# Directed graph convolutions and multi-head attention over a batch of graphs

A Trainium2 kernel in raw Bass, and a series of changes to it. Each change is traced through the code, then its result is given.

The kernel runs `digcn_layer` and `mha_layer` over a batch of graphs of 256 nodes and 384 features; `for_graphs` unrolls the first and last graph and loops over the rest two at a time. The sync engine issues the DMAs, the tensor engine does the matmuls and transposes into PSUM, ScalarE does normalisation and exponentials, VectorE does statistics, splits and score reductions, and GpSimd does powers, masks and folds. Projection operands are split into a high and a low `F32R` part, and `split_terms` names the three products of them that are summed. Buffers are fixed SBUF and PSUM tensors, some doubled by graph parity, and `neg_scores` is a ring of eight head slots. Within a layer, ordering between engines, and between dependent steps on one engine, comes from semaphores, most of whose counts grow by a fixed amount per graph.

## The inputs

The reference program's inputs, by name, type and shape:

~~~text
x: float32 [32, 256, 384]
adj: float32 [32, 256, 256]
L0_gnn_W_left: float32 [384, 384]
L0_gnn_b_left: float32 [384]
L0_gnn_W_self: float32 [384, 384]
L0_gnn_b_self: float32 [384]
L0_gnn_W_right: float32 [384, 384]
L0_gnn_b_right: float32 [384]
L0_gnn_gamma: float32 [384]
L0_gnn_beta: float32 [384]
L1_gnn_Wq: float32 [384, 384]
L1_gnn_bq: float32 [384]
L1_gnn_Wk: float32 [384, 384]
L1_gnn_bk: float32 [384]
L1_gnn_Wv: float32 [384, 384]
L1_gnn_bv: float32 [384]
L1_gnn_beta: float32 []
L2_gnn_Wq: float32 [384, 384]
L2_gnn_Wk: float32 [384, 384]
L2_gnn_Wv: float32 [384, 384]
L2_gnn_bv: float32 [384]
L2_gnn_Wo: float32 [384, 384]
L2_gnn_bo: float32 [384]
L3_gnn_Wl: float32 [2, 384, 384]
L3_gnn_bl: float32 [2, 384]
L3_gnn_Ws: float32 [2, 384, 384]
L3_gnn_bs: float32 [2, 384]
L3_gnn_Wr: float32 [2, 384, 384]
L3_gnn_br: float32 [2, 384]
L3_gnn_ln_w: float32 [2, 384]
L3_gnn_ln_b: float32 [2, 384]
~~~

## The kernel

This version passes the check below. Parts that the changes do not touch are left out, as marked.

~~~python
from contextlib import ExitStack
import concourse.bass as bass
from concourse import mybir
F32 = mybir.dt.float32
F32R = mybir.dt.float32r
ACT = mybir.ActivationFunctionType
ALU = mybir.AluOpType
AX = mybir.AxisListType.X
P = 128
NODES = 256
D = 384
HEADS = 12
HD = D // HEADS
RT = NODES // P
CT = D // P
PER_TILE = P // HD
LN_EPS_PRE = 1e-5
LN_EPS_GNN = 1e-12
MASKED = -9.0e15
LARGE = 3.0e38
def wait(eng, sem, value):
    if isinstance(value, int) and value <= 0:
        return
    eng.wait_ge(sem, value)
def wait_apart(eng, once, value):
    eng.wait_ge(once, value)
def rows(dram, b):
    return dram[bass.ds(b, 1)].rearrange("a (t p) n -> p (a t) n", p=P)
def chunks(dram):
    return dram.rearrange("(c p) n -> p c n", p=P)
def spread(vector):
    return vector.partition_broadcast(P)
def for_graphs(eng, graphs, body):
    assert graphs % 2 == 0 and graphs >= 4
    body(0, 0, True, False)
    with eng.Fori(0, graphs // 2 - 1) as turn:
        body(turn * 2 + 1, 1, False, False)
        body(turn * 2 + 2, 0, False, False)
    body(graphs - 1, 1, False, True)
def release(nc, sems):
    nc.clear_and_free_semaphores(sems)
    nc.all_engine_barrier()
def split_terms(hi, lo):
    return ((hi[0], hi[1]), (hi[0], lo[1]), (lo[0], hi[1]))
def make_constants(nc, pool, ident, upper, lower, made):
    pool.memset(ident[:], 0.0).then_inc(made, 1)
    pool.wait_ge(made, 1)
    pool.affine_select(out=ident[:], in_=ident[:], compare_op=ALU.not_equal, fill=1.0, base=0,
                       pattern=[[-1, P]], channel_multiplier=1).then_inc(made, 1)
    if upper is None:
        return 2
    pool.memset(upper[:], 1.0).then_inc(made, 1)
    pool.memset(lower[:], 1.0).then_inc(made, 1)
    pool.wait_ge(made, 4)
    pool.affine_select(out=upper[:], in_=upper[:], compare_op=ALU.is_gt, fill=0.0, base=0,
                       pattern=[[0, RT], [-1, P]], channel_multiplier=1).then_inc(made, 1)
    pool.affine_select(out=lower[:], in_=lower[:], compare_op=ALU.is_gt, fill=0.0, base=0,
                       pattern=[[0, RT], [1, P]], channel_multiplier=-1).then_inc(made, 1)
    return 6
def digcn_layer(nc, tag, graphs, src, adj, weights, biases, gamma, beta, residual, dst, norm):
    scale = float(D) ** -0.5
    with ExitStack() as ctx:
        def sb(name, shape, dt=F32):
            return ctx.enter_context(nc.sbuf_tensor(f"{tag}_{name}", shape, dt))
        def ps(name, shape):
            return ctx.enter_context(nc.psum_tensor(f"{tag}_{name}", shape, F32))
        sems = []
        ctx.callback(lambda: release(nc, sems))
        def sem(name):
            sems.append(nc.alloc_semaphore(f"{tag}_{name}"))
            return sems[-1]
        ident = sb("ident", [P, P])
        upper = sb("upper", [P, RT, P])
        lower = sb("lower", [P, RT, P])
        w_raw = sb("w_raw", [P, 3, CT, D])
        w_hi = sb("w_hi", [P, 3, CT, D], F32R)
        w_lo = sb("w_lo", [P, 3, CT, D], F32R)
        bias = sb("bias", [P, 3, D])
        gamma_sb = sb("gamma", [P, D])
        beta_sb = sb("beta", [P, D])
        x_sb = sb("x", [P, RT, D])
        h_sb = sb("h", [P, RT, D])
        ht_hi = sb("ht_hi", [P, CT, NODES], F32R)
        ht_lo = sb("ht_lo", [P, CT, NODES], F32R)
        adj_sb = sb("adj", [P, RT, NODES])
        exp_sb = sb("exp", [P, RT, NODES])
        delta = sb("delta", [P, RT, NODES])
# ... lines 88 to 91 left out
        proj = sb("proj", [P, 3, RT, D])
        ctx_sb = sb("ctx", [P, RT, D])
        normed = sb("normed", [P, RT, D])
        scaled = sb("scaled", [P, RT, D])
        res_sb = sb("res", [P, RT, D])
        out_sb = sb("out", [P, RT, D])
        pre_stats = sb("pre_stats", [P, RT, 6])
        pre_mv = sb("pre_mv", [P, RT, 2])
        pre_var = sb("pre_var", [P, RT])
        pre_rstd = sb("pre_rstd", [P, RT])
        pre_shift = sb("pre_shift", [P, RT])
        minus_half = sb("minus_half", [P, RT])
        neg_max = sb("neg_max", [P, RT])
        row_max = sb("row_max", [P, RT])
        exp_sum = sb("exp_sum", [P, RT])
        delta_sum = sb("delta_sum", [P, RT])
        diag = sb("diag", [P, RT])
        denom = sb("denom", [P, RT])
        inv = sb("inv", [P, RT])
        post_stats = sb("post_stats", [P, RT, 6])
        post_mv = sb("post_mv", [P, RT, 2])
        post_sq = sb("post_sq", [P, RT])
        post_full = sb("post_full", [P, RT])
        post_var = sb("post_var", [P, RT])
        post_pow = sb("post_pow", [P, RT])
# ... lines 117 to 161 left out
        def _(sp):
            def load_front(b):
                if norm:
                    wait(sp, h_ready, 2 * b)
                    sp.dma_start(x_sb[:], rows(src, b)).then_inc(x_loaded, 16)
                else:
                    wait(sp, ht_ready, 2 * b)
                    sp.dma_start(h_sb[:], rows(src, b)).then_inc(h_ready, 16)
            def load_adj(b):
                wait(sp, delta_made, 2 * b)
                sp.dma_start(adj_sb[:], rows(adj, b)).then_inc(adj_loaded, 16)
            def load_res(b):
                wait(sp, out_made, b)
                sp.dma_start(res_sb[:], rows(residual, b)).then_inc(res_loaded, 16)
            def store(b):
                sp.wait_ge(out_made, b + 1)
                sp.dma_start(rows(dst, b), out_sb[:]).then_inc(stored, 16)
            load_front(0)
            for m in range(3):
                sp.dma_start(w_raw[:, m], chunks(weights[m])).then_inc(w_loaded, 16)
            load_adj(0)
            for m in range(3):
                sp.dma_start(bias[:, m], spread(biases[m])).then_inc(vec_loaded, 16)
            sp.dma_start(gamma_sb[:], spread(gamma)).then_inc(vec_loaded, 16)
            sp.dma_start(beta_sb[:], spread(beta)).then_inc(vec_loaded, 16)
            load_front(1)
            if residual is not None:
# ... lines 189 to 204 left out
        def _(pool):
            made = make_constants(nc, pool, ident, upper, lower, consts_made)
            assert made == n_consts
            pool.memset(minus_half[:], -0.5).then_inc(half_made, 1)
            pool.wait_ge(half_made, 1)
            pool.wait_ge(vec_loaded, 16 * 5)
            def pre_power(b):
                if norm:
                    pool.wait_ge(pre_steps, 5 * b + 4)
                    pool.tensor_tensor(pre_rstd[:], pre_var[:], minus_half[:], ALU.pow).then_inc(pre_pow, 1)
            def post_power(b):
                pool.wait_ge(post_steps, 9 * b + 7)
                pool.tensor_tensor(post_pow[:], post_var[:], minus_half[:], ALU.pow).then_inc(post_pow_made, 1)
            def affine(b):
                g = gamma_sb[:].unsqueeze(1).to_broadcast([P, RT, D])
                a = beta_sb[:].unsqueeze(1).to_broadcast([P, RT, D])
                pool.wait_ge(normed_made, 2 * b + 2)
                pool.tensor_tensor(scaled[:], normed[:], g, ALU.mult).then_inc(gamma_done, 1)
                pool.wait_ge(gamma_done, b + 1)
                wait(pool, out_made, b)
                pool.tensor_tensor(scaled[:], scaled[:], a, ALU.add).then_inc(beta_done, 1)
            def graph(b, parity, first, last):
                if not first:
                    post_power(b - 1)
                if not last:
                    pre_power(b + 1)
                if not first:
                    affine(b - 1)
# ... lines 233 to 237 left out
        def _(act):
            for m in range(3):
                act.wait_ge(w_loaded, 48)
                nc.scalar.copy(w_hi[:, m], w_raw[:, m]).then_inc(w_hi_made, 1)
            def normalise(b):
                if norm:
                    act.wait_ge(pre_steps, 5 * b + 5)
                    wait(act, ht_ready, 2 * b)
                    for t in range(RT):
                        nc.scalar.activation(h_sb[:, t], x_sb[:, t], ACT.Relu, bias=pre_shift[:, t:t + 1],
                                             scale=pre_rstd[:, t:t + 1]).then_inc(h_ready, 1)
            def split_ht(b):
                for n, (c0, c1) in enumerate(((0, 2), (2, 3))):
                    act.wait_ge(ht_ready, 2 * b + n + 1)
                    nc.scalar.copy(ht_hi[:, c0:c1], ht_ps[n][:, 0:c1 - c0]).then_inc(ht_hi_made, 1)
            def exponentials(b):
                act.wait_ge(max_steps, 2 * b + 2)
                wait(act, inv_steps, 2 * b)
                for t in range(RT):
                    nc.scalar.activation(exp_sb[:, t], u_ps[:, t], ACT.Exp, bias=neg_max[:, t:t + 1], scale=scale,
                                         accum_out=exp_sum[:, t:t + 1]).then_inc(exp_made, 1)
            def post_normalise(b):
                act.wait_ge(post_steps, 9 * b + 9)
                wait(act, gamma_done, b)
                for t in range(RT):
                    nc.scalar.activation(normed[:, t], ctx_sb[:, t], ACT.Identity, bias=post_shift[:, t:t + 1],
                                         scale=post_scale[:, t:t + 1]).then_inc(normed_made, 1)
            def graph(b, parity, first, last):
                exponentials(b)
                if not last:
                    normalise(b + 1)
                if not first:
                    post_normalise(b - 1)
                if not last:
                    split_ht(b + 1)
# ... lines 273 to 277 left out
        def _(dve):
            for m in range(3):
                dve.wait_ge(w_hi_made, m + 1)
                nc.vector.tensor_tensor(w_lo[:, m], w_raw[:, m], w_hi[:, m].bitcast(F32),
                                        ALU.subtract).then_inc(w_split, 1)
            dve.wait_ge(vec_loaded, 16 * 5)
            dve.wait_ge(consts_made, n_consts)
            def pre_norm(b):
                if not norm:
                    return
                dve.wait_ge(x_loaded, 16 * b + 16)
                for t in range(RT):
                    last_stats = nc.vector.bn_stats(pre_stats[:, t], x_sb[:, t])
                last_stats.then_inc(pre_steps, 1)
                dve.wait_ge(pre_steps, 5 * b + 1)
                wait(dve, h_ready, 2 * b)
                wait_apart(dve, vec_loaded, 16 * 5)
                for t in range(RT):
                    nc.vector.bn_aggr(pre_mv[:, t], pre_stats[:, t]).then_inc(pre_steps, 1)
                dve.wait_ge(pre_steps, 5 * b + 3)
                nc.vector.tensor_scalar(pre_var[:], pre_mv[:, :, 1], LN_EPS_PRE, None, ALU.add).then_inc(pre_steps, 1)
            def pre_norm_end(b):
                if not norm:
                    return
                dve.wait_ge(pre_pow, b + 1)
                nc.vector.scalar_tensor_tensor(out=pre_shift[:], in0=pre_mv[:, :, 0], scalar=-1.0, in1=pre_rstd[:],
                                               op0=ALU.mult, op1=ALU.mult).then_inc(pre_steps, 1)
            def split_ht(b):
                for n, (c0, c1) in enumerate(((0, 2), (2, 3))):
                    dve.wait_ge(ht_hi_made, 2 * b + n + 1)
                    nc.vector.tensor_tensor(ht_lo[:, c0:c1], ht_ps[n][:, 0:c1 - c0], ht_hi[:, c0:c1].bitcast(F32),
                                            ALU.subtract).then_inc(ht_split, 1)
            def maxima(b):
                dve.wait_ge(u_ready, b + 1)
                nc.vector.tensor_reduce(row_max[:], u_ps[:], AX, ALU.max).then_inc(max_steps, 1)
                dve.wait_ge(max_steps, 2 * b + 1)
                nc.vector.tensor_scalar(neg_max[:], row_max[:], -scale, None, ALU.mult).then_inc(max_steps, 1)
            def add_self(b):
                for t in range(RT):
                    dve.wait_ge(ctx_ready, 2 * b + t + 1)
                    nc.vector.scalar_tensor_tensor(out=ctx_sb[:, t], in0=proj[:, 1, t], scalar=diag[:, t:t + 1],
                                                   in1=ctx_ps[t][:, 0:D], op0=ALU.mult,
                                                   op1=ALU.add).then_inc(ctx_made, 1)
                dve.wait_ge(ctx_made, 2 * b + 2)
                for t in range(RT):
                    nc.vector.bn_stats(post_stats[:, t], ctx_sb[:, t]).then_inc(post_steps, 1)
                dve.wait_ge(post_steps, 9 * b + 2)
                wait_apart(dve, vec_loaded, 16 * 5)
                for t in range(RT):
                    nc.vector.bn_aggr(post_mv[:, t], post_stats[:, t]).then_inc(post_steps, 1)
                dve.wait_ge(post_steps, 9 * b + 4)
                nc.vector.tensor_tensor(post_sq[:], post_mv[:, :, 1], inv[:], ALU.mult).then_inc(post_steps, 1)
                dve.wait_ge(post_steps, 9 * b + 5)
                nc.vector.tensor_tensor(post_full[:], post_sq[:], inv[:], ALU.mult).then_inc(post_steps, 1)
                dve.wait_ge(post_steps, 9 * b + 6)
                nc.vector.tensor_scalar(post_var[:], post_full[:], LN_EPS_GNN, None, ALU.add).then_inc(post_steps, 1)
            def add_self_end(b):
                dve.wait_ge(post_pow_made, b + 1)
                nc.vector.tensor_tensor(post_scale[:], post_pow[:], inv[:], ALU.mult).then_inc(post_steps, 1)
                dve.wait_ge(post_steps, 9 * b + 8)
                nc.vector.scalar_tensor_tensor(out=post_shift[:], in0=post_mv[:, :, 0], scalar=-1.0,
                                               in1=post_scale[:], op0=ALU.mult, op1=ALU.mult).then_inc(post_steps, 1)
            def weigh(b):
                dve.wait_ge(adj_loaded, 16 * b + 16)
                for t in range(RT):
                    dve.wait_ge(exp_made, 2 * b + t + 1)
                    nc.vector.tensor_tensor_reduce(delta[:, t], exp_sb[:, t], adj_sb[:, t], 1.0, 0.0, ALU.mult,
                                                   ALU.add, delta_sum[:, t:t + 1]).then_inc(delta_made, 1)
                dve.wait_ge(delta_made, 2 * b + 2)
                for t in range(RT):
                    nc.vector.tensor_tensor_reduce(diag_junk[:, t], delta[:, t, t * P:(t + 1) * P], ident[:], 1.0, 0.0,
                                                   ALU.mult, ALU.add, diag[:, t:t + 1]).then_inc(diag_made, 1)
                nc.vector.scalar_tensor_tensor(out=denom[:], in0=exp_sum[:], scalar=1e-10, in1=delta_sum[:],
                                               op0=ALU.mult, op1=ALU.add).then_inc(inv_steps, 1)
                dve.wait_ge(inv_steps, 2 * b + 1)
                nc.vector.reciprocal(inv[:], denom[:]).then_inc(inv_steps, 1)
            def store_proj(b, n):
                m, t = n // RT, n % RT
                dve.wait_ge(proj_ready, 6 * b + n + 1)
                nc.vector.tensor_tensor(proj[:, m, t], proj_ps[n % 2][:, 0:D], bias[:, m],
                                        ALU.add).then_inc(proj_stored, 1)
            def store_dt(b):
                dve.wait_ge(dt_ready, b + 1)
                nc.vector.tensor_tensor(left_t[:], dt_ps[:, 0:2], upper[:], ALU.mult).then_inc(dt_stored, 1)
                nc.vector.tensor_tensor(right_t[:], dt_ps[:, 0:2], lower[:], ALU.mult).then_inc(dt_stored, 1)
                nc.vector.tensor_copy(off_t[:], dt_ps[:, 2:4]).then_inc(dt_stored, 1)
            def finish(b):
                dve.wait_ge(beta_done, b + 1)
                wait(dve, stored, 16 * b)
                if residual is None:
                    nc.vector.tensor_scalar(out_sb[:], scaled[:], 0.0, None, ALU.max).then_inc(out_made, 1)
                else:
                    dve.wait_ge(res_loaded, 16 * b + 16)
                    nc.vector.scalar_tensor_tensor(out=out_sb[:], in0=scaled[:], scalar=0.0, in1=res_sb[:],
                                                   op0=ALU.max, op1=ALU.add).then_inc(out_made, 1)
# ... lines 373 to 400 left out
        def _(pe):
            pe.wait_ge(consts_made, n_consts)
            def transpose_h(b):
                pe.wait_ge(h_ready, h_per * (b + 1))
                for c in range(CT):
                    for t in range(RT):
                        done = nc.tensor.transpose(ht_ps[c // 2][:, c % 2, t * P:(t + 1) * P],
                                                   h_sb[:, t, c * P:(c + 1) * P], ident[:])
                    if c > 0:
                        done.then_inc(ht_ready, 1)
# ... lines 411 to 431 left out
            def transpose_delta(b):
                pe.wait_ge(delta_made, 2 * b + 2)
                wait(pe, dt_stored, 3 * b)
                for n, (j, i) in enumerate(((0, 0), (1, 1), (1, 0), (0, 1))):
                    done = nc.tensor.transpose(dt_ps[:, n], delta[:, i, j * P:(j + 1) * P], ident[:])
                done.then_inc(dt_ready, 1)
# ... lines 438 to 447 left out
            transpose_h(0)
            pe.wait_ge(w_split, 3)
            def graph(b, parity, first, last):
                scores(b)
                project(b)
                transpose_delta(b)
                if not last:
                    transpose_h(b + 1)
                attend(b)
            for_graphs(pe, graphs, graph)
def mha_layer(nc, tag, graphs, src, adj, weights, qk_bias, v_bias, beta, w_out, out_bias, scale, dst):
    masked = beta is not None
    mats = 3 if w_out is None else 4
    groups = HEADS // PER_TILE
    with ExitStack() as ctx:
        def sb(name, shape, dt=F32):
            return ctx.enter_context(nc.sbuf_tensor(f"{tag}_{name}", shape, dt))
        def ps(name, shape):
            return ctx.enter_context(nc.psum_tensor(f"{tag}_{name}", shape, F32))
        sems = []
        ctx.callback(lambda: release(nc, sems))
        def sem(name):
            sems.append(nc.alloc_semaphore(f"{tag}_{name}"))
            return sems[-1]
        ident = sb("ident", [P, P])
        w_hi = sb("w_hi", [P, mats, CT, D], F32R)
        w_lo = sb("w_lo", [P, mats, CT, D], F32R)
        w_raw = sb("w_raw", [P, CT, D])
        qk_bias_sb = sb("qk_bias", [P, 2, CT])
        v_bias_sb = sb("v_bias", [P, D])
        beta_raw = sb("beta_raw", [P, 1])
        beta_sb = sb("beta", [P, 1])
        out_bias_sb = sb("out_bias", [P, D])
        x_sb = sb("x", [P, RT, D])
        h_sb = sb("h", [P, RT, D])
        ht_hi = sb("ht_hi", [P, CT, NODES], F32R)
# ... lines 484 to 486 left out
        v_sb = [sb(f"v{n}", [P, RT, D]) for n in range(2)]
        adj_sb = sb("adj", [P, RT, NODES])
        adj_mask = sb("adj_mask", [P, RT, NODES])
        adj_beta = sb("adj_beta", [P, RT, NODES])
        sbias = [sb(f"sbias{n}", [P, RT, NODES]) for n in range(2)]
        neg_scores = sb("neg_scores", [P, 2 * PER_TILE, RT, NODES])
# ... lines 493 to 495 left out
        exp_sum = [sb(f"exp_sum{n}", [P, HEADS, RT]) for n in range(2)]
        inv = sb("inv", [P, HEADS, RT])
        att_t = sb("att_t", [P, CT, NODES])
        att = sb("att", [P, RT, D])
        res_sb = sb("res", [P, RT, D])
        out_sb = sb("out", [P, RT, D])
        stats = sb("stats", [P, RT, 6])
        mv = sb("mv", [P, RT, 2])
        var = sb("var", [P, RT])
        rstd = sb("rstd", [P, RT])
        shift = sb("shift", [P, RT])
        minus_half = sb("minus_half", [P, RT])
        if not masked:
            fold = [sb(f"fold{n}", [P, PER_TILE * RT, NODES >> (n + 1)]) for n in range(7)]
            neg_sum = [sb(f"neg_sum{n}", [P, HEADS, RT, 1]) for n in range(2)]
            sum_counts = sb("sum_counts", [P, HEADS, RT])
            keep = sb("keep", [P, HEADS, RT])
            inv_sum = sb("inv_sum", [P, HEADS, RT])
            att_t_hi = sb("att_t_hi", [P, CT, NODES], F32R)
            att_t_lo = sb("att_t_lo", [P, CT, NODES], F32R)
            res_bias = sb("res_bias", [P, RT, D])
        s_ps = [ps(f"s_ps{n}", [P, RT, NODES]) for n in range(2)]
        t_ps = [ps(f"t_ps{n}", [P, RT, NODES]) for n in range(2)]
        o_ps = ps("o_ps", [P, 512])
        c_ps = ps("c_ps", [P, 512])
        f_ps = [ps(f"f_ps{n}", [P, 512]) for n in range(2)]
        ident_made = sem("ident_made")
        half_made = sem("half_made")
        w_loaded = sem("w_loaded")
        vec_loaded = sem("vec_loaded")
        w_hi_made = sem("w_hi_made")
        w_split = sem("w_split")
# ... lines 528 to 572 left out
        def ahead(b, parity, s):
            return (b, parity, s) if s < HEADS else (b + 1, 1 - parity, s - HEADS)
        def feature(s):
            place, chunk = s // CT, s % CT
            return chunk * P + place * HD
        def ring(parity, s):
            return (parity + s // PER_TILE) % 2 * PER_TILE + s % PER_TILE
        @block.sync
        def _(sp):
            def load_x(b):
                wait(sp, h_ready, 2 * b)
                sp.dma_start(x_sb[:], rows(src, b)).then_inc(x_loaded, 16)
            def load_adj(b):
                wait(sp, sbias_made, b)
                sp.dma_start(adj_sb[:], rows(adj, b)).then_inc(adj_loaded, 16)
            def load_res(b):
                wait(sp, out_made if masked else res_bias_made, b)
                sp.dma_start(res_sb[:], rows(src, b)).then_inc(res_loaded, 16)
            def stack(b, parity):
                sp.wait_ge(qk_split, 6 * b + 6)
                wait_apart(sp, w_loaded, 16)
                wait(sp, scores_ready, HEADS * (b - 1))
                for place in range(PER_TILE):
                    rows_of = parts[HD * place:HD * (place + 1)]
                    for n, part, which in ((0, slice(0, 3, 2), slice(0, 2)),
                                           (1, slice(0, 1), slice(0, 1)),
                                           (1, slice(3, 4), slice(1, 2)),
                                           (2, slice(1, 2), slice(0, 1)),
                                           (2, slice(2, 3), slice(1, 2))):
                        sp.dma_start(stacks[parity][HD * n:HD * (n + 1), place, :, which].bitcast(F32),
                                     rows_of[:, :, part].bitcast(F32)).then_inc(stacked[place], 16)
            def store(b):
                sp.wait_ge(out_made, out_per * b + out_per)
                sp.dma_start(rows(dst, b), out_sb[:]).then_inc(stored, 16)
            load_x(0)
            for m in range(mats):
                wait(sp, w_split, m)
                sp.dma_start(w_raw[:], chunks(w_out if m == 3 else weights[m])).then_inc(w_loaded, 16)
                if m == 0:
                    load_adj(0)
                    sp.dma_start(v_bias_sb[:], spread(v_bias)).then_inc(vec_loaded, 16)
                    if masked:
                        for n in range(2):
                            sp.dma_start(qk_bias_sb[:, n], qk_bias[n]).then_inc(vec_loaded, 16)
                        sp.dma_start(beta_raw[:], spread(beta)).then_inc(vec_loaded, 16)
                    else:
                        sp.dma_start(out_bias_sb[:], spread(out_bias)).then_inc(vec_loaded, 16)
            load_x(1)
            load_adj(1)
# ... lines 622 to 637 left out
            sp.wait_ge(stored, 16 * graphs)
        @block.gpsimd
        def _(pool):
            make_constants(nc, pool, ident, None, None, ident_made)
            pool.memset(minus_half[:], -0.5).then_inc(half_made, 1)
            pool.wait_ge(half_made, 1)
            def power(b):
                pool.wait_ge(stat_steps, 5 * b + 4)
                pool.tensor_tensor(rstd[:], var[:], minus_half[:], ALU.pow).then_inc(pow_made, 1)
            def make_sbias(b, parity):
                pool.wait_ge(adj_loaded, 16 * b + 16)
                wait(pool, sbias_made, b)
                wait_apart(pool, half_made, 1)
                pool.tensor_scalar(adj_mask[:], adj_sb[:], 0.0, MASKED / scale, ALU.is_le,
                                   ALU.mult).then_inc(mask_steps, 1)
                pool.tensor_scalar(adj_beta[:], adj_sb[:], beta_sb[:, 0:1], None, ALU.mult).then_inc(mask_steps, 1)
                pool.wait_ge(mask_steps, 2 * b + 2)
                wait(pool, scores_read, 2 * HEADS * (b - 1))
                pool.tensor_tensor(sbias[parity][:], adj_mask[:], adj_beta[:], ALU.add).then_inc(sbias_made, 1)
            def fold_scores(b, parity, g):
                at = ring(parity, g * PER_TILE)
                pool.wait_ge(scores_read, 2 * HEADS * b + 2 * PER_TILE * (g + 1))
                wait(pool, keep_steps, 3 * (b - 1))
                values = neg_scores[:, at:at + PER_TILE].rearrange("p h t n -> p (h t) n")
                for n in range(folds):
                    width = NODES >> (n + 1)
                    wait(pool, fold_steps, folds * groups * b + folds * g + n)
                    to = (fold[n][:] if n < folds - 1 else neg_sum[parity][:, g * PER_TILE:(g + 1) * PER_TILE]
                          .rearrange("p h t n -> p (h t) n"))
                    pool.tensor_tensor(to, values[:, :, 0:width], values[:, :, width:2 * width],
                                       ALU.add).then_inc(fold_steps, 1)
                    values = to
            def add_out_bias(b):
                pool.wait_ge(res_loaded, 16 * b + 16)
                wait(pool, out_made, out_per * b)
                pool.tensor_tensor(res_bias[:], res_sb[:], out_bias_sb[:].unsqueeze(1).to_broadcast([P, RT, D]),
                                   ALU.add).then_inc(res_bias_made, 1)
            def add_res(b):
                pool.wait_ge(att_made, 2 * b + 2)
                pool.wait_ge(res_loaded, 16 * b + 16)
                wait(pool, stored, 16 * b)
                pool.tensor_tensor(out_sb[:], att[:], res_sb[:], ALU.add).then_inc(out_made, 1)
# ... lines 680 to 683 left out
            else:
                pool.wait_ge(vec_loaded, 16 * vectors)
            def graph(b, parity, first, last):
                if not last:
# ... lines 688 to 705 left out
        def _(act):
            for m in range(mats):
                act.wait_ge(w_loaded, 16 * (m + 1))
                nc.scalar.copy(w_hi[:, m], w_raw[:]).then_inc(w_hi_made, 1)
            act.wait_ge(vec_loaded, 16 * vectors)
            def normalise(b):
                act.wait_ge(stat_steps, 5 * b + 5)
                wait(act, ht_ready, 2 * b)
                for t in range(RT):
                    nc.scalar.activation(h_sb[:, t], x_sb[:, t], ACT.Relu, bias=shift[:, t:t + 1],
                                         scale=rstd[:, t:t + 1]).then_inc(h_ready, 1)
            def split_ht(b):
                for n, (c0, c1) in enumerate(((0, 2), (2, 3))):
                    act.wait_ge(ht_ready, 2 * b + n + 1)
                    nc.scalar.copy(ht_hi[:, c0:c1].rearrange("p c n -> p (c n)"),
                                   f_ps[n][:, 0:(c1 - c0) * NODES]).then_inc(ht_hi_made, 1)
# ... lines 722 to 742 left out
            def store_pt(b, parity, s):
                act.wait_ge(pt_ready, HEADS * b + s + 1)
                wait(act, mixed, groups * b + s // PER_TILE - 1)
                nc.scalar.copy(probs_t[:, ring(parity, s)], t_ps[s % 2][:]).then_inc(pt_stored_act, 1)
            def store_mix(b, g):
                act.wait_ge(mixed, groups * b + g + 1)
                wait(act, c_ready, 2 * b)
                nc.scalar.copy(att_t[:, g], o_ps[:, 0:NODES]).then_inc(mix_stored, 1)
            def split_att(b):
                wait(act, y_ready, 2 * b)
                for n, (c0, c1) in enumerate(((0, 2), (2, 3))):
                    act.wait_ge(at_ready, 2 * b + n + 1)
                    nc.scalar.copy(att_t_hi[:, c0:c1].rearrange("p c n -> p (c n)"),
                                   f_ps[n][:, 0:(c1 - c0) * NODES]).then_inc(at_hi_made, 1)
# ... lines 757 to 784 left out
        def _(dve):
            if masked:
                dve.wait_ge(vec_loaded, 16 * vectors)
                nc.vector.tensor_scalar(beta_sb[:], beta_raw[:], 1.0 / scale, None, ALU.mult).then_inc(beta_scaled, 1)
            for m in range(mats):
                dve.wait_ge(w_hi_made, m + 1)
                nc.vector.tensor_tensor(w_lo[:, m], w_raw[:], w_hi[:, m].bitcast(F32),
                                        ALU.subtract).then_inc(w_split, 1)
            dve.wait_ge(vec_loaded, 16 * vectors)
            def norm_start(b):
                dve.wait_ge(x_loaded, 16 * b + 16)
                for t in range(RT):
                    last_stats = nc.vector.bn_stats(stats[:, t], x_sb[:, t])
                last_stats.then_inc(stat_steps, 1)
                dve.wait_ge(stat_steps, 5 * b + 1)
                wait(dve, h_ready, 2 * b)
                wait_apart(dve, w_split, mats)
                for t in range(RT):
                    nc.vector.bn_aggr(mv[:, t], stats[:, t]).then_inc(stat_steps, 1)
                dve.wait_ge(stat_steps, 5 * b + 3)
                nc.vector.tensor_scalar(var[:], mv[:, :, 1], LN_EPS_PRE, None, ALU.add).then_inc(stat_steps, 1)
            def norm_end(b):
                dve.wait_ge(pow_made, b + 1)
                nc.vector.scalar_tensor_tensor(out=shift[:], in0=mv[:, :, 0], scalar=-1.0, in1=rstd[:],
                                               op0=ALU.mult, op1=ALU.mult).then_inc(stat_steps, 1)
            def split_ht(b):
                for n, (c0, c1) in enumerate(((0, 2), (2, 3))):
                    dve.wait_ge(ht_hi_made, 2 * b + n + 1)
                    nc.vector.tensor_tensor(ht_lo[:, c0:c1].rearrange("p c n -> p (c n)"),
                                            f_ps[n][:, 0:(c1 - c0) * NODES],
                                            ht_hi[:, c0:c1].rearrange("p c n -> p (c n)").bitcast(F32),
                                            ALU.subtract).then_inc(ht_split, 1)
            def split_qk(b, t):
                for n in range(2):
                    dve.wait_ge(qk_hi_made, 6 * b + 2 * t + n + 1)
                    to, bank, high = parts[:, t, 2 * n + 1], f_ps[n][:, 0:NODES], parts[:, t, 2 * n].bitcast(F32)
                    if masked:
                        nc.vector.scalar_tensor_tensor(out=to, in0=bank, scalar=qk_bias_sb[:, n, t:t + 1], in1=high,
                                                       op0=ALU.add, op1=ALU.subtract).then_inc(qk_split, 1)
                    else:
                        nc.vector.tensor_tensor(to, bank, high, ALU.subtract).then_inc(qk_split, 1)
            def store_v(b, parity):
                wait(dve, mixed, groups * (b - 1))
                for t in range(RT):
                    dve.wait_ge(v_ready, 2 * b + t + 1)
                    nc.vector.tensor_tensor(v_sb[parity][:, t], f_ps[t][:, 0:D], v_bias_sb[:],
                                            ALU.add).then_inc(v_stored, 1)
            def make_sbias(b, parity):
                dve.wait_ge(adj_loaded, 16 * b + 16)
                nc.vector.tensor_scalar(sbias[parity][:], adj_sb[:], 1.0 / scale, None, ALU.mult).then_inc(sbias_made, 1)
            def read_scores(b, parity, s):
                if s == 0:
                    dve.wait_ge(sbias_made, b + 1)
                wait(dve, exp_made, 2 * (HEADS * b + s - 7))
                if not masked and s % PER_TILE == 0:
                    wait(dve, fold_steps, folds * (groups * b + s // PER_TILE - 1))
                dve.wait_ge(scores_ready, HEADS * b + s + 1)
                wait_apart(dve, w_split, mats)
                for t in range(RT):
                    nc.vector.tensor_tensor_reduce(neg_scores[:, ring(parity, s), t], s_ps[s % 2][:, t],
                                                   sbias[parity][:, t], -scale, LARGE, ALU.add, ALU.min,
                                                   neg_max[parity][:, s, t:t + 1]).then_inc(scores_read, 1)
            def store_pt(b, parity, s):
                dve.wait_ge(pt_ready, HEADS * b + s + 1)
                wait(dve, mixed, groups * b + s // PER_TILE - 1)
                nc.vector.tensor_copy(probs_t[:, ring(parity, s)], t_ps[s % 2][:]).then_inc(pt_stored_dve, 1)
            def invert_sums(b, parity):
                dve.wait_ge(exp_made, 2 * HEADS * (b + 1))
                if masked:
                    nc.vector.reciprocal(inv[:], exp_sum[parity][:]).then_inc(inv_made, 1)
                    return
                dve.wait_ge(fold_steps, folds * groups * (b + 1))
                nc.vector.tensor_scalar(sum_counts[:], neg_sum[parity][:, :, :, 0], 0.0, None,
                                        ALU.not_equal).then_inc(keep_steps, 1)
                nc.vector.reciprocal(inv_sum[:], exp_sum[parity][:]).then_inc(keep_steps, 1)
# ... lines 860 to 862 left out
                dve.wait_ge(keep_steps, 3 * b + 3)
                nc.vector.tensor_tensor(inv[:], keep[:], inv_sum[:], ALU.mult).then_inc(inv_made, 1)
            def store_att(b, t):
                if t == 0:
# ... lines 867 to 872 left out
                nc.vector.tensor_tensor(
                    att[:, t].rearrange("p (c j d) -> p j c d", c=CT, d=HD),
                    c_ps[:, 0:D].rearrange("p (j c d) -> p j c d", j=PER_TILE, d=HD),
                    inv[:, :, t].rearrange("p (j c) -> p j c", c=CT).unsqueeze(3).to_broadcast([P, PER_TILE, CT, HD]),
                    ALU.mult).then_inc(att_made, 1)
            def split_att(b):
                for n, (c0, c1) in enumerate(((0, 2), (2, 3))):
                    dve.wait_ge(at_hi_made, 2 * b + n + 1)
                    nc.vector.tensor_tensor(att_t_lo[:, c0:c1].rearrange("p c n -> p (c n)"),
                                            f_ps[n][:, 0:(c1 - c0) * NODES],
                                            att_t_hi[:, c0:c1].rearrange("p c n -> p (c n)").bitcast(F32),
                                            ALU.subtract).then_inc(at_split, 1)
            def finish(b, t):
                if t == 0:
                    dve.wait_ge(res_bias_made, b + 1)
                    wait(dve, stored, 16 * b)
                dve.wait_ge(y_ready, 2 * b + t + 1)
                nc.vector.tensor_tensor(out_sb[:, t], c_ps[:, 0:D], res_bias[:, t], ALU.add).then_inc(out_made, 1)
# ... lines 891 to 929 left out
            for t in range(RT):
                store_att(graphs - 1, t)
            if not masked:
                split_att(graphs - 1)
                for t in range(RT):
                    finish(graphs - 1, t)
        @block.tensor
        def _(pe):
            pe.wait_ge(ident_made, 2)
            def transpose_h(b):
                pe.wait_ge(h_ready, 2 * b + 2)
                if not masked:
                    wait(pe, at_split, 2 * (b - 2))
                for c in range(CT):
                    for t in range(RT):
                        done = nc.tensor.transpose(f_ps[c // 2][:, (c % 2 * RT + t) * P:(c % 2 * RT + t + 1) * P],
                                                   h_sb[:, t, c * P:(c + 1) * P], ident[:])
                    if c > 0:
                        done.then_inc(ht_ready, 1)
            def project_qk(b, c_out):
                if c_out == 0:
                    pe.wait_ge(ht_split, 2 * b + 2)
                for n in range(2):
                    wait(pe, qk_split, 6 * b + 2 * (c_out - 1) + n + 1 if c_out else 0)
                    for k, (left, right) in enumerate(split_terms((w_hi, ht_hi), (w_lo, ht_lo))):
                        for c in range(CT):
# ... lines 956 to 959 left out
            def project_v(b):
                for t in range(RT):
                    pe.wait_ge(qk_split, 6 * b + 5 + t)
                    for k, (left, right) in enumerate(split_terms((ht_hi, w_hi), (ht_lo, w_lo))):
                        for c in range(CT):
                            done = nc.tensor.matmul(f_ps[t][:, 0:D], left[:, c, t * P:(t + 1) * P], right[:, 2, c],
                                                    start=(k == 0 and c == 0), stop=(k == 2 and c == CT - 1))
                    done.then_inc(v_ready, 1)
            def make_scores(b, parity, s):
# ... lines 969 to 973 left out
                for t in range(RT):
                    done = nc.tensor.matmul(s_ps[s % 2][:, t], stack[0:joined, place, chunk, 0, t * P:(t + 1) * P],
                                            stack[0:joined, place, chunk, 1], start=True, stop=True)
                done.then_inc(scores_ready, 1)
            def transpose_probs(b, s):
                pe.wait_ge(exp_made, 2 * (HEADS * b + s + 1))
# ... lines 980 to 1017 left out
            def project_out(b, t):
                if t == 0:
                    pe.wait_ge(at_split, 2 * b + 2)
                wait(pe, out_made, 2 * b + t)
                for k, (left, right) in enumerate(split_terms((att_t_hi, w_hi), (att_t_lo, w_lo))):
# ... lines 1023 to 1048 left out
            transpose_h(0)
            pe.wait_ge(w_split, mats)
            for c in range(CT):
                project_qk(0, c)
# ... lines 1053 to 1063 left out
def program(nc, ins, out):
    graphs = ins["x"].shape[0]
    x, adj = ins["x"], ins["adj"]
    def between(name):
        return nc.dram_tensor(name, (graphs, NODES, D), F32, kind="Internal").ap()
    def g(layer, *names):
        return [ins[f"{layer}_gnn_{n}"] for n in names]
# ... lines 1071 to 1084 left out
TURNED = ("L0_gnn_W_left", "L0_gnn_W_self", "L0_gnn_W_right", "L2_gnn_Wq", "L2_gnn_Wk", "L2_gnn_Wv", "L2_gnn_Wo",
          "L3_gnn_Wl", "L3_gnn_Ws", "L3_gnn_Wr")
COLUMNS = ("L1_gnn_bq", "L1_gnn_bk")
# ... lines 1088 to 1098 left out
def build(arrays):
    import concourse.bacc as bacc
    nc = bacc.Bacc("TRN2", target_bir_lowering=False, num_devices=1)
    ins = {name: nc.dram_tensor(f"in_{name}", a.shape, F32, kind="ExternalInput").ap() for name, a in arrays.items()}
    out = nc.dram_tensor("out", arrays["x"].shape, F32, kind="ExternalOutput").ap()
    program(nc, ins, out)
    return nc
def kernel(**inputs):
    from concourse.bass_utils import run_bass_kernel_spmd
    arrays = lay_out(inputs)
    nc = build(arrays)
    got = run_bass_kernel_spmd(nc, [{f"in_{name}": a for name, a in arrays.items()}], core_ids=[0])
    return got.results[0]["out"]
~~~

## The check

Each version is built for the chip and then run in the instruction-level simulator with its race detector on. The run must end, and the outputs must be finite and agree with the reference within bounds. A version can fail by a data race (a PSUM bank conflict among them), a semaphore race, a deadlock, NaN or inf, wrong values, a read of memory that it has not written, or a refusal by the build. The simulator fills memory that was never written with NaN and refuses most reads of bytes that still belong to an earlier tile.

## Change 1, to the kernel above

This one passes the check and is taken as given; later changes start from it.

~~~diff
--- before.py
+++ after.py
@@ -22,8 +22,6 @@
     if isinstance(value, int) and value <= 0:
         return
     eng.wait_ge(sem, value)
-def wait_apart(eng, once, value):
-    eng.wait_ge(once, value)
 def rows(dram, b):
     return dram[bass.ds(b, 1)].rearrange("a (t p) n -> p (a t) n", p=P)
 def chunks(dram):
@@ -101,6 +99,7 @@
         pre_rstd = sb("pre_rstd", [P, RT])
         pre_shift = sb("pre_shift", [P, RT])
         minus_half = sb("minus_half", [P, RT])
+        gate = sb("gate", [P, 2])
         neg_max = sb("neg_max", [P, RT])
         row_max = sb("row_max", [P, RT])
         exp_sum = sb("exp_sum", [P, RT])
@@ -291,7 +290,7 @@
                 last_stats.then_inc(pre_steps, 1)
                 dve.wait_ge(pre_steps, 5 * b + 1)
                 wait(dve, h_ready, 2 * b)
-                wait_apart(dve, vec_loaded, 16 * 5)
+                nc.vector.memset(gate[:, 0:1], 0.0)
                 for t in range(RT):
                     nc.vector.bn_aggr(pre_mv[:, t], pre_stats[:, t]).then_inc(pre_steps, 1)
                 dve.wait_ge(pre_steps, 5 * b + 3)
@@ -322,7 +321,7 @@
                 for t in range(RT):
                     nc.vector.bn_stats(post_stats[:, t], ctx_sb[:, t]).then_inc(post_steps, 1)
                 dve.wait_ge(post_steps, 9 * b + 2)
-                wait_apart(dve, vec_loaded, 16 * 5)
+                nc.vector.memset(gate[:, 1:2], 0.0)
                 for t in range(RT):
                     nc.vector.bn_aggr(post_mv[:, t], post_stats[:, t]).then_inc(post_steps, 1)
                 dve.wait_ge(post_steps, 9 * b + 4)
@@ -464,11 +463,8 @@
             return ctx.enter_context(nc.sbuf_tensor(f"{tag}_{name}", shape, dt))
         def ps(name, shape):
             return ctx.enter_context(nc.psum_tensor(f"{tag}_{name}", shape, F32))
-        sems = []
-        ctx.callback(lambda: release(nc, sems))
         def sem(name):
-            sems.append(nc.alloc_semaphore(f"{tag}_{name}"))
-            return sems[-1]
+            return ctx.enter_context(nc.semaphore(f"{tag}_{name}"))
         ident = sb("ident", [P, P])
         w_hi = sb("w_hi", [P, mats, CT, D], F32R)
         w_lo = sb("w_lo", [P, mats, CT, D], F32R)
@@ -505,6 +501,7 @@
         rstd = sb("rstd", [P, RT])
         shift = sb("shift", [P, RT])
         minus_half = sb("minus_half", [P, RT])
+        gate = sb("gate", [P, HEADS + 1])
         if not masked:
             fold = [sb(f"fold{n}", [P, PER_TILE * RT, NODES >> (n + 1)]) for n in range(7)]
             neg_sum = [sb(f"neg_sum{n}", [P, HEADS, RT, 1]) for n in range(2)]
@@ -589,9 +586,8 @@
                 wait(sp, out_made if masked else res_bias_made, b)
                 sp.dma_start(res_sb[:], rows(src, b)).then_inc(res_loaded, 16)
             def stack(b, parity):
+                wait(sp, scores_ready, HEADS * (b - 1))
                 sp.wait_ge(qk_split, 6 * b + 6)
-                wait_apart(sp, w_loaded, 16)
-                wait(sp, scores_ready, HEADS * (b - 1))
                 for place in range(PER_TILE):
                     rows_of = parts[HD * place:HD * (place + 1)]
                     for n, part, which in ((0, slice(0, 3, 2), slice(0, 2)),
@@ -647,10 +643,10 @@
             def make_sbias(b, parity):
                 pool.wait_ge(adj_loaded, 16 * b + 16)
                 wait(pool, sbias_made, b)
-                wait_apart(pool, half_made, 1)
+                pool.tensor_tensor(adj_beta[:], adj_sb[:], beta_sb[:].unsqueeze(2).to_broadcast([P, RT, NODES]),
+                                   ALU.mult).then_inc(mask_steps, 1)
                 pool.tensor_scalar(adj_mask[:], adj_sb[:], 0.0, MASKED / scale, ALU.is_le,
                                    ALU.mult).then_inc(mask_steps, 1)
-                pool.tensor_scalar(adj_beta[:], adj_sb[:], beta_sb[:, 0:1], None, ALU.mult).then_inc(mask_steps, 1)
                 pool.wait_ge(mask_steps, 2 * b + 2)
                 wait(pool, scores_read, 2 * HEADS * (b - 1))
                 pool.tensor_tensor(sbias[parity][:], adj_mask[:], adj_beta[:], ALU.add).then_inc(sbias_made, 1)
@@ -798,7 +794,7 @@
                 last_stats.then_inc(stat_steps, 1)
                 dve.wait_ge(stat_steps, 5 * b + 1)
                 wait(dve, h_ready, 2 * b)
-                wait_apart(dve, w_split, mats)
+                nc.vector.memset(gate[:, HEADS:], 0.0)
                 for t in range(RT):
                     nc.vector.bn_aggr(mv[:, t], stats[:, t]).then_inc(stat_steps, 1)
                 dve.wait_ge(stat_steps, 5 * b + 3)
@@ -839,7 +835,7 @@
                 if not masked and s % PER_TILE == 0:
                     wait(dve, fold_steps, folds * (groups * b + s // PER_TILE - 1))
                 dve.wait_ge(scores_ready, HEADS * b + s + 1)
-                wait_apart(dve, w_split, mats)
+                nc.vector.memset(gate[:, s:s + 1], 0.0)
                 for t in range(RT):
                     nc.vector.tensor_tensor_reduce(neg_scores[:, ring(parity, s), t], s_ps[s % 2][:, t],
                                                    sbias[parity][:, t], -scale, LARGE, ALU.add, ALU.min,
~~~

## Change 2, on top of change 1

~~~diff
--- before.py
+++ after.py
@@ -99,7 +99,7 @@
         pre_rstd = sb("pre_rstd", [P, RT])
         pre_shift = sb("pre_shift", [P, RT])
         minus_half = sb("minus_half", [P, RT])
-        gate = sb("gate", [P, 2])
+        gate = sb("gate", [P, 1])
         neg_max = sb("neg_max", [P, RT])
         row_max = sb("row_max", [P, RT])
         exp_sum = sb("exp_sum", [P, RT])
@@ -321,7 +321,7 @@
                 for t in range(RT):
                     nc.vector.bn_stats(post_stats[:, t], ctx_sb[:, t]).then_inc(post_steps, 1)
                 dve.wait_ge(post_steps, 9 * b + 2)
-                nc.vector.memset(gate[:, 1:2], 0.0)
+                nc.vector.memset(gate[:], 0.0)
                 for t in range(RT):
                     nc.vector.bn_aggr(post_mv[:, t], post_stats[:, t]).then_inc(post_steps, 1)
                 dve.wait_ge(post_steps, 9 * b + 4)
@@ -463,8 +463,11 @@
             return ctx.enter_context(nc.sbuf_tensor(f"{tag}_{name}", shape, dt))
         def ps(name, shape):
             return ctx.enter_context(nc.psum_tensor(f"{tag}_{name}", shape, F32))
+        sems = []
+        ctx.callback(lambda: release(nc, sems))
         def sem(name):
-            return ctx.enter_context(nc.semaphore(f"{tag}_{name}"))
+            sems.append(nc.alloc_semaphore(f"{tag}_{name}"))
+            return sems[-1]
         ident = sb("ident", [P, P])
         w_hi = sb("w_hi", [P, mats, CT, D], F32R)
         w_lo = sb("w_lo", [P, mats, CT, D], F32R)
@@ -501,7 +504,7 @@
         rstd = sb("rstd", [P, RT])
         shift = sb("shift", [P, RT])
         minus_half = sb("minus_half", [P, RT])
-        gate = sb("gate", [P, HEADS + 1])
+        gate = sb("gate", [P, 1])
         if not masked:
             fold = [sb(f"fold{n}", [P, PER_TILE * RT, NODES >> (n + 1)]) for n in range(7)]
             neg_sum = [sb(f"neg_sum{n}", [P, HEADS, RT, 1]) for n in range(2)]
@@ -794,7 +797,7 @@
                 last_stats.then_inc(stat_steps, 1)
                 dve.wait_ge(stat_steps, 5 * b + 1)
                 wait(dve, h_ready, 2 * b)
-                nc.vector.memset(gate[:, HEADS:], 0.0)
+                nc.vector.memset(gate[:], 0.0)
                 for t in range(RT):
                     nc.vector.bn_aggr(mv[:, t], stats[:, t]).then_inc(stat_steps, 1)
                 dve.wait_ge(stat_steps, 5 * b + 3)
@@ -835,7 +838,7 @@
                 if not masked and s % PER_TILE == 0:
                     wait(dve, fold_steps, folds * (groups * b + s // PER_TILE - 1))
                 dve.wait_ge(scores_ready, HEADS * b + s + 1)
-                nc.vector.memset(gate[:, s:s + 1], 0.0)
+                nc.vector.memset(gate[:], 0.0)
                 for t in range(RT):
                     nc.vector.tensor_tensor_reduce(neg_scores[:, ring(parity, s), t], s_ps[s % 2][:, t],
                                                    sbias[parity][:, t], -scale, LARGE, ALU.add, ALU.min,
~~~

The change narrows `gate` to one column in both layers, so that all `memset` calls in a layer write it, and returns `mha_layer` to semaphores freed by `release`. Two things are to be checked: whether `release` clears `mha_layer`'s semaphores only after every engine is done with them, and whether successive `memset` writes to the one `gate` column are ordered.

`ctx.callback(lambda: release(nc, sems))` is registered before the first buffer, so `ExitStack` unwinds it last. The sync stream ends with `sp.wait_ge(stored, 16 * graphs)`, the last store needs the final `out_made`, and VectorE's last `store_att` or `finish` feeds that. `nc.all_engine_barrier()` follows the clear, and the kernel above passes with the same `release`. This place holds.

The `memset` calls in `pre_norm`, `add_self` and `norm_start` are each followed by two `bn_aggr` and a wait for their increments. The one in `read_scores` carries no `then_inc`. In graph 0, step 0 waits for `scores_ready` at 1, writes `gate` and runs two reductions. For step 1 the `exp_made` count is 2(1 - 7) = -12, so `wait` returns. `scores_ready` at 2 comes from matmuls into `s_ps[1]`, the bank that step 0 does not read.

The second `memset` is therefore held only by the tensor engine's count, not by the end of the first. The Trainium skill ("VectorE: DVE Perf Modes") says the drain is no data-visibility fence. The two writes race on `gate`. Both store zero and `gate` is scratch, so a chip's outputs would not suffer; the detector's rule is broken.

Verdict: it fails with a data race.

Result: the version failed with a data race.

~~~text
RaceCondition: Single-core race (core 0)
WRITE(l1_gate) without proper synchronization with prior op WRITE(l1_gate) which is DVE instruction #1401, but this WRITE is only synchronized with DVE instructions through #1398.
Prior Instruction I-2297 : DVE Memset wait:S[l1_scores_ready]>=1 out=[dt.float32@l1_gate_set:[[1, 128], [1, 1]]] mode=Const constant=0 
Current Instruction I-2301 : DVE Memset wait:S[l1_scores_ready]>=2 out=[dt.float32@l1_gate_set:[[1, 128], [1, 1]]] mode=Const constant=0 
~~~

## Change 3, on top of change 1

~~~diff
--- before.py
+++ after.py
@@ -290,7 +290,7 @@
                 last_stats.then_inc(pre_steps, 1)
                 dve.wait_ge(pre_steps, 5 * b + 1)
                 wait(dve, h_ready, 2 * b)
-                nc.vector.memset(gate[:, 0:1], 0.0)
+                nc.vector.memset(gate[:], 0.0)
                 for t in range(RT):
                     nc.vector.bn_aggr(pre_mv[:, t], pre_stats[:, t]).then_inc(pre_steps, 1)
                 dve.wait_ge(pre_steps, 5 * b + 3)
@@ -463,8 +463,11 @@
             return ctx.enter_context(nc.sbuf_tensor(f"{tag}_{name}", shape, dt))
         def ps(name, shape):
             return ctx.enter_context(nc.psum_tensor(f"{tag}_{name}", shape, F32))
+        sems = []
+        ctx.callback(lambda: release(nc, sems))
         def sem(name):
-            return ctx.enter_context(nc.semaphore(f"{tag}_{name}"))
+            sems.append(nc.alloc_semaphore(f"{tag}_{name}"))
+            return sems[-1]
         ident = sb("ident", [P, P])
         w_hi = sb("w_hi", [P, mats, CT, D], F32R)
         w_lo = sb("w_lo", [P, mats, CT, D], F32R)
@@ -835,7 +838,7 @@
                 if not masked and s % PER_TILE == 0:
                     wait(dve, fold_steps, folds * (groups * b + s // PER_TILE - 1))
                 dve.wait_ge(scores_ready, HEADS * b + s + 1)
-                nc.vector.memset(gate[:, s:s + 1], 0.0)
+                nc.vector.memset(gate[:], 0.0)
                 for t in range(RT):
                     nc.vector.tensor_tensor_reduce(neg_scores[:, ring(parity, s), t], s_ps[s % 2][:, t],
                                                    sbias[parity][:, t], -scale, LARGE, ALU.add, ALU.min,
~~~

The change makes the `memset` in `pre_norm` and in `read_scores` write all of `gate`, and returns `mha_layer` to semaphores freed by `release`. Two things are to be checked: whether `memset` writes to overlapping columns of `gate` are ordered against each other in both layers, and whether `release` clears `mha_layer`'s semaphores only after every engine is done with them.

In `digcn_layer`, `pre_norm` now writes both columns and `add_self` writes the second. After the first, VectorE waits for `pre_steps` at `5 * b + 3`, raised by the `bn_aggr` behind it; after the second it waits for `post_steps` at `9 * b + 4`. That layer is ordered.

In `mha_layer` each `read_scores` now writes all 13 columns, so consecutive steps overlap. Its `memset` has no `then_inc`. In graph 0, step 0 passes `sbias_made` at 1 and `scores_ready` at 1, then writes `gate`. Step 1 computes an `exp_made` count of 2(0 + 1 - 7) = -12, which `wait` drops, and passes `scores_ready` at 2. The tensor engine raises that count for `s_ps[1]`, while step 0 reads `s_ps[0]`, so it says nothing about the first `memset`. The second write to `gate` meets an unordered first write, a data race. Both write zero into scratch, so a chip's results would be the same; only the check's rule is broken.

`release` is registered first and unwinds last, behind `sp.wait_ge(stored, 16 * graphs)`, and a barrier follows its clear. It does not decide.

Verdict: it fails with a data race.

Result: the version failed with a data race.

~~~text
RaceCondition: Single-core race (core 0)
WRITE(l1_gate) without proper synchronization with prior op WRITE(l1_gate) which is DVE instruction #1401, but this WRITE is only synchronized with DVE instructions through #1398.
Prior Instruction I-2297 : DVE Memset wait:S[l1_scores_ready]>=1 out=[dt.float32@l1_gate_set:[[13, 128], [1, 13]]] mode=Const constant=0 
Current Instruction I-2301 : DVE Memset wait:S[l1_scores_ready]>=2 out=[dt.float32@l1_gate_set:[[13, 128], [1, 13]]] mode=Const constant=0 
~~~

## Change 4, on top of change 1

~~~diff
--- before.py
+++ after.py
@@ -99,7 +99,6 @@
         pre_rstd = sb("pre_rstd", [P, RT])
         pre_shift = sb("pre_shift", [P, RT])
         minus_half = sb("minus_half", [P, RT])
-        gate = sb("gate", [P, 2])
         neg_max = sb("neg_max", [P, RT])
         row_max = sb("row_max", [P, RT])
         exp_sum = sb("exp_sum", [P, RT])
@@ -290,7 +289,6 @@
                 last_stats.then_inc(pre_steps, 1)
                 dve.wait_ge(pre_steps, 5 * b + 1)
                 wait(dve, h_ready, 2 * b)
-                nc.vector.memset(gate[:, 0:1], 0.0)
                 for t in range(RT):
                     nc.vector.bn_aggr(pre_mv[:, t], pre_stats[:, t]).then_inc(pre_steps, 1)
                 dve.wait_ge(pre_steps, 5 * b + 3)
@@ -321,7 +319,6 @@
                 for t in range(RT):
                     nc.vector.bn_stats(post_stats[:, t], ctx_sb[:, t]).then_inc(post_steps, 1)
                 dve.wait_ge(post_steps, 9 * b + 2)
-                nc.vector.memset(gate[:, 1:2], 0.0)
                 for t in range(RT):
                     nc.vector.bn_aggr(post_mv[:, t], post_stats[:, t]).then_inc(post_steps, 1)
                 dve.wait_ge(post_steps, 9 * b + 4)
@@ -501,7 +498,6 @@
         rstd = sb("rstd", [P, RT])
         shift = sb("shift", [P, RT])
         minus_half = sb("minus_half", [P, RT])
-        gate = sb("gate", [P, HEADS + 1])
         if not masked:
             fold = [sb(f"fold{n}", [P, PER_TILE * RT, NODES >> (n + 1)]) for n in range(7)]
             neg_sum = [sb(f"neg_sum{n}", [P, HEADS, RT, 1]) for n in range(2)]
@@ -586,8 +582,8 @@
                 wait(sp, out_made if masked else res_bias_made, b)
                 sp.dma_start(res_sb[:], rows(src, b)).then_inc(res_loaded, 16)
             def stack(b, parity):
+                sp.wait_ge(qk_split, 6 * b + 6)
                 wait(sp, scores_ready, HEADS * (b - 1))
-                sp.wait_ge(qk_split, 6 * b + 6)
                 for place in range(PER_TILE):
                     rows_of = parts[HD * place:HD * (place + 1)]
                     for n, part, which in ((0, slice(0, 3, 2), slice(0, 2)),
@@ -643,10 +639,9 @@
             def make_sbias(b, parity):
                 pool.wait_ge(adj_loaded, 16 * b + 16)
                 wait(pool, sbias_made, b)
-                pool.tensor_tensor(adj_beta[:], adj_sb[:], beta_sb[:].unsqueeze(2).to_broadcast([P, RT, NODES]),
-                                   ALU.mult).then_inc(mask_steps, 1)
                 pool.tensor_scalar(adj_mask[:], adj_sb[:], 0.0, MASKED / scale, ALU.is_le,
                                    ALU.mult).then_inc(mask_steps, 1)
+                pool.tensor_scalar(adj_beta[:], adj_sb[:], beta_sb[:, 0:1], None, ALU.mult).then_inc(mask_steps, 1)
                 pool.wait_ge(mask_steps, 2 * b + 2)
                 wait(pool, scores_read, 2 * HEADS * (b - 1))
                 pool.tensor_tensor(sbias[parity][:], adj_mask[:], adj_beta[:], ALU.add).then_inc(sbias_made, 1)
@@ -794,7 +789,6 @@
                 last_stats.then_inc(stat_steps, 1)
                 dve.wait_ge(stat_steps, 5 * b + 1)
                 wait(dve, h_ready, 2 * b)
-                nc.vector.memset(gate[:, HEADS:], 0.0)
                 for t in range(RT):
                     nc.vector.bn_aggr(mv[:, t], stats[:, t]).then_inc(stat_steps, 1)
                 dve.wait_ge(stat_steps, 5 * b + 3)
@@ -835,7 +829,6 @@
                 if not masked and s % PER_TILE == 0:
                     wait(dve, fold_steps, folds * (groups * b + s // PER_TILE - 1))
                 dve.wait_ge(scores_ready, HEADS * b + s + 1)
-                nc.vector.memset(gate[:, s:s + 1], 0.0)
                 for t in range(RT):
                     nc.vector.tensor_tensor_reduce(neg_scores[:, ring(parity, s), t], s_ps[s % 2][:, t],
                                                    sbias[parity][:, t], -scale, LARGE, ALU.add, ALU.min,
~~~

The change removes `gate` and its `memset` calls, puts the `qk_split` wait first in `stack`, and computes `adj_beta` after `adj_mask` with `tensor_scalar`. Two things are to be checked: whether the waits that now directly precede `bn_aggr` and `tensor_tensor_reduce` all hold those instructions, and whether the reordered waits in `stack` both hold its first `dma_start`.

In `norm_start` VectorE's stream has `stat_steps` at `5 * b + 1`, then `h_ready` at `2 * b`, then `bn_aggr`; the stream passes each wait only when its count is met. The first covers `bn_stats`, the second the `normalise` of graph b-1, which used the shift made from the old `mv`. `pre_norm` has the same pair with `pre_steps`, and `add_self` has `post_steps` at `9 * b + 2`. In `read_scores`, step k needs `exp_made` at 2(k - 7), so step k-8 has left the eight-slot ring, and `scores_ready` at k + 1. At each unmasked group G, `fold_steps` at `folds` times (G - 1) covers group G-2, the slots' last tenant. The reductions are held.

In `stack`, `qk_split` at `6 * b + 6` and `scores_ready` at 12(b - 1) both precede the first `dma_start`. The Trainium skill ("DMA: Bandwidth & Descriptors") places semaphore waits on the issuing sequencer before dispatch, so both hold in either order.

`make_sbias` gives `mask_steps` two increments per graph, and its sum waits for `2 * b + 2`, so the swapped products are both complete.

Verdict: it passes the check.

Result: the version passed the check.
